# A change to a kernel

A Trainium2 kernel in raw Bass. Each change is traced through the code before it is run; then its result is given, and at the end why.

## The inputs

From the reference program:

~~~python
kernel_name = 'mk_prb_d1_jaxref_r8_68d156'
~~~

The reference program's inputs, by name, type and shape:

~~~text
L0_attn_x: float32 [8, 512, 128]
L0_attn_Wq: float32 [128, 128]
L0_attn_Wv: float32 [128, 128]
L0_attn_Wc: float32 [128, 128]
L0_attn_identity: float32 [128]
L0_attn_W_lh: float32 [128, 128]
L0_attn_W_rh: float32 [128, 128]
L0_ffn_theta: float32 [128, 128]
L0_ffn_phi: float32 [128, 128]
L0_ffn_theta_noise: float32 [128, 128]
L0_ffn_phi_noise: float32 [128, 128]
~~~

## The kernel

This version passes the check below.

~~~python
from contextlib import ExitStack
import math
import concourse.bass as bass
from concourse import mybir
ALU = mybir.AluOpType
ACT = mybir.ActivationFunctionType
F32 = mybir.dt.float32
I32 = mybir.dt.int32
BF16 = mybir.dt.bfloat16
AX = mybir.AxisListType
LN_EPS = 1e-5
RMS_EPS = 1e-6
NORM_EPS = 1e-8
POLAR_ITERS = 12
STEPS = 16
WARM = 4
TOL = 2e-5
FIRST = 4
GUESSES = WARM - 1
TWO_PI_A = 6.28125
TWO_PI_B = 0.0019350051879882812
TWO_PI_C = 2.0 * math.pi - TWO_PI_A - TWO_PI_B
ROUND = 12582912.0
SIN_MAX = 3.1415925
LN_ITER = 1
def bass_layer(nc, x, Wq, Wv, Wc, identity, W_lh, W_rh, theta, phi, theta_noise, phi_noise, out):
    B, T, C = x.shape
    P = C
    NCHUNK = T // STEPS
    GROUPS = B * NCHUNK // P
    GB = B // GROUPS
    TILES = GROUPS * STEPS
    GW = GROUPS * P
    BANK = 512
    BT = BANK // P
    BATCHES = TILES // BT
    XQ = 4
    QS = STEPS // XQ
    FFN_PASSES = 2
    FC = P // FFN_PASSES
    F0 = FIRST * GROUPS
    assert P == 128 and GROUPS == 2 and GB * NCHUNK == P and WARM == FFN_PASSES + 2 and F0 % BT == 0
    DVE_PROJ = [("u", t) for t in range(F0 + BT, TILES)] + [("u", t) for t in range(BT)]
    ACT_PROJ = [("u", t) for t in range(BT, F0)]
    V0 = TILES - F0 - len(ACT_PROJ)
    ACT_PROJ += [("v", t) for t in range(V0)]
    DVE_PROJ += [("v", t) for t in range(V0, TILES)]
    OUT_BATCHES = [(t, BT) for t in range(0, TILES - BT, BT)] + [(t, BT // 2) for t in range(TILES - BT, TILES, BT // 2)]
    BATCH_OF = [(b, t - first, n) for b, (first, n) in enumerate(OUT_BATCHES) for t in range(first, first + n)]
    ctx = ExitStack()
    with ctx:
        def sb(name, shape, dt=F32):
            return ctx.enter_context(nc.sbuf_tensor(name, shape, dt))
        def sem(name):
            return ctx.enter_context(nc.semaphore(name))
        bank = [ctx.enter_context(nc.psum_tensor(f"bank{i}", [P, BANK], F32)) for i in range(8)]
        X = sb("X", [P, GROUPS, STEPS, C])
        XN = sb("XN", [P, GROUPS, STEPS, C])
        XF = sb("XF", [P, GROUPS, STEPS, C])
        OUT = sb("OUT", [P, GROUPS, STEPS, C])
        XNT = sb("XNT", [P, STEPS * GW])
        UT = sb("UT", [P, STEPS * GW])
        VT = sb("VT", [P, STEPS * GW])
        WT = sb("WT", [P, STEPS * GW])
        RT = sb("RT", [P, STEPS * GW])
        EDGE = [sb(f"EDGE{g}", [P, GB, NCHUNK + 1]) for g in range(GROUPS)]
        EDGE_R = [sb(f"EDGE_R{g}", [P, GB, NCHUNK + 1]) for g in range(GROUPS)]
        EDGE_RI = [sb(f"EDGE_RI{g}", [P, GB, NCHUNK + 1]) for g in range(GROUPS)]
        START = [sb(f"START{g}", [P, P]) for g in range(GROUPS)]
        SQ = [sb(f"SQ{g}", [P, P]) for g in range(GROUPS)]
        MIX = [sb(f"MIX{g}", [P, P]) for g in range(GROUPS)]
        Q = [sb(f"Q{g}", [P, P]) for g in range(GROUPS)]
        SQ16 = [sb(f"SQ16_{g}", [P, P], BF16) for g in range(GROUPS)]
        Q16 = [sb(f"Q16_{g}", [P, P], BF16) for g in range(GROUPS)]
        MEAN16 = sb("MEAN16", [P, P], BF16)
        EPS_MEAN16 = sb("EPS_MEAN16", [P, P], BF16)
        ONES16 = sb("ONES16", [P, P], BF16)
        DIFF = [sb(f"DIFF{g}", [P, P]) for g in range(GROUPS)]
        STATS = sb("STATS", [P, TILES, 6])
        MV = sb("MV", [P, TILES, 2])
        SD = sb("SD", [P, TILES])
        RSTD = sb("RSTD", [P, TILES])
        SHIFT = sb("SHIFT", [P, TILES])
        WQ = sb("WQ", [P, P])
        WV = sb("WV", [P, P])
        WC = sb("WC", [P, P])
        WVT = sb("WVT", [P, P])
        WCT = sb("WCT", [P, P])
        MT = sb("MT", [P, P])
        WP = [sb(f"WP{m}", [P, P]) for m in range(2)]
        PX = [sb(f"PX{m}", [P, P]) for m in range(2)]
        PXT = [[sb(f"PXT{m}_{par}", [P, P]) for m in range(2)] for par in range(2)]
        PP = [sb(f"PP{m}", [P, P]) for m in range(2)]
        SSW = sb("SSW", [P, 2])
        NRM = sb("NRM", [P, 2])
        NRE = sb("NRE", [P, 2])
        NRI = sb("NRI", [P, 2])
        ROOT_OF_ONE = sb("ROOT_OF_ONE", [P, 2])
        H0 = sb("H0", [P, 1])
        IDENT = sb("IDENT", [P, P])
        IDENT15 = sb("IDENT15", [P, P])
        ONES_WIDE = sb("ONES_WIDE", [P, BANK])
        ONES = ONES_WIDE[:, 0:P]
        MEAN = sb("MEAN", [P, P])
        EPS_MEAN = sb("EPS_MEAN", [P, P])
        EPS_LN = sb("EPS_LN", [P, 1])
        ANG = sb("ANG", [P, 2, P])
        NOISE = sb("NOISE", [P, 2, P])
        TURN = sb("TURN", [P, 2, P])
        CS = sb("CS", [P, FFN_PASSES, 2, FC])
        RPACK = [sb(f"RPACK{i}", [P, P]) for i in range(2)]
        FSQ = sb("FSQ", [P, 2, 2 * FC])
        FS = sb("FS", [P, 2, FC])
        FR = sb("FR", [P, 2, FC])
        PV = sb("PV", [P, 2, P])
        RINV = sb("RINV", [P, TILES])
        SAMES = sb("SAMES", [1, P])
        SAME = sb("SAME", [1, 1])
        FLAG = sb("FLAG", [1, 2], I32)
        x_view = x.rearrange("(g b) (k j) c -> g (b k) j c", g=GROUPS, j=STEPS)
        out_view = out.rearrange("(g b) (k j) c -> g (b k) j c", g=GROUPS, j=STEPS)
        names = """wp_loaded w_loaded h0_loaded ang_loaded ones_ready consts_ready ident_ready id15_ready
            polar_ss polar_tot polar_nrm polar_inv polar_nre wp_transposed w_transposed wt_copied
            gram_done pp_done next_done px_copied
            stats_done mv_done sd_done rstd_done shift_done xn_dve xn_act xn_pool xt_done xt_copied mt_done mt_copied
            u_done u_copied v_done v_copied ang_sum turn_a turn_b turn_c turn_d cs_done
            ffn_done ffn_sq ffn_sum ffn_root xf_done h0_placed edge_init start_saved
            pv_done pack_init pack_done rt_done rinv_done y_done out_done
            same_done same_tot same_row flag_ready stored""".split()
        S = {n: sem(n) for n in names}
        x_loaded = [sem(f"x_loaded{q}") for q in range(XQ)]
        w_ready = [sem(f"w_ready{g}") for g in range(GROUPS)]
        y_ready = [sem(f"y_ready{g}") for g in range(GROUPS)]
        m_ready = [sem(f"m_ready{g}") for g in range(GROUPS)]
        sq_ready = [sem(f"sq_ready{g}") for g in range(GROUPS)]
        q_ready = [sem(f"q_ready{g}") for g in range(GROUPS)]
        s_ready = [sem(f"s_ready{g}") for g in range(GROUPS)]
        r_ready = [sem(f"r_ready{g}") for g in range(GROUPS)]
        ri_ready = [sem(f"ri_ready{g}") for g in range(GROUPS)]
        pxt_copied = [sem(f"pxt_copied{m}") for m in range(2)]
        same = [sem(f"same{g}") for g in range(GROUPS)]
        OT = PXT[POLAR_ITERS % 2]
        GRAM, NEXT, NEXTT, PRE = bank[0:2], bank[2:4], bank[4:6], bank[6:8]
        Y, SUM, SIDE, ROW_R = bank[0:2], bank[2:4], bank[4:6], bank[6:8]
        def cols(j, g):
            return slice(j * GW + g * P, j * GW + (g + 1) * P)
        def split(ap):
            return ap.rearrange("p (b k) -> p b k", b=GB)
        def edge_new(buf):
            return buf[:, :, 1:NCHUNK + 1]
        def edge_old(buf):
            return buf[:, :, 0:NCHUNK]
        def r_of(j, g):
            return edge_new(EDGE_R[g]) if j == STEPS - 1 else split(RT[:, cols(j, g)])
        def r_before(j, g):
            return r_of(j - 1, g) if j else edge_old(EDGE_R[g])
        def state(j, g):
            return edge_new(EDGE[g]) if j == STEPS - 1 else split(WT[:, cols(j, g)])
        def guess_start(j, g):
            return split(UT[:, cols(j, g)])
        LAGS = 7
        START_AT = (3, 6)
        OUT_AT = (WARM - 1) * TILES
        def done(p, j):
            return p * STEPS + j - FIRST
        def passes(eng, one_pass):
            for p in range(WARM):
                one_pass(p, F0 if p == 0 else 0, p * TILES, 0)
        def more_passes(eng, one_pass):
            eng.wait_ge(S["flag_ready"], 1)
            more = eng.value_load(FLAG[0:1, 0:1], min_val=0, max_val=1)
            with eng.If(more > 0):
                with eng.Fori(WARM, NCHUNK - 1 + GUESSES) as p:
                    one_pass(p, 0, None, 0)
                one_pass(NCHUNK - 1 + GUESSES, 0, OUT_AT, 1)
            eng.end_ifs()
        def slots(n0, at):
            for n in range(n0, TILES + (LAGS if at == OUT_AT else 0)):
                yield n, *divmod(n, GROUPS)
        def side_slot(at, n):
            return -1 if at is None else at + n
        def guess(at):
            return at is not None and at < OUT_AT
        def renewed(at):
            return at is None or at > TILES
        def ri_count(p):
            return p - 1
        def low(at):
            return at is not None and at < 2 * TILES
        def ffn_item(slot, again):
            k = slot - TILES
            return k if 0 <= k < FFN_PASSES * TILES and not again else None
        def out_item(slot, again):
            m = slot - OUT_AT
            return (m, again * TILES + m) if 0 <= m < TILES else (None, None)
        def batch(m, again):
            b, i, n = BATCH_OF[m]
            return again * len(OUT_BATCHES) + b, i, n
        def y_bank(b):
            return (SIDE[0], SIDE[1], ROW_R[1])[b % 3]
        def proj(kind):
            return (MT, UT) if kind == "u" else (WVT, VT)
        block = ctx.enter_context(nc.Block())
        @block.sync
        def _(sp):
            sp.dma_start(WP[0][:, :], W_lh).then_inc(S["wp_loaded"], 16)
            for q in range(XQ):
                for g in range(GROUPS):
                    sp.dma_start(X[:, g, q * QS:(q + 1) * QS, :],
                                 x_view[g, :, q * QS:(q + 1) * QS, :]).then_inc(x_loaded[q], 16)
                if q == 0:
                    for src, dst in ((Wv, WV), (Wc, WC), (Wq, WQ)):
                        sp.dma_start(dst[:, :], src).then_inc(S["w_loaded"], 16)
            def store(t):
                for j in range(QS, STEPS + 1, QS):
                    sp.wait_ge(S["out_done"], t * TILES + j * GROUPS)
                    for g in range(GROUPS):
                        sp.dma_start(out_view[g, :, j - QS:j, :],
                                     OUT[:, g, j - QS:j, :]).then_inc(S["stored"], 16)
                sp.wait_ge(S["stored"], 16 * (t + 1) * XQ * GROUPS)
            store(0)
            sp.wait_ge(S["flag_ready"], 1)
            more = sp.value_load(FLAG[0:1, 0:1], min_val=0, max_val=1)
            with sp.If(more > 0):
                store(1)
            sp.end_ifs()
        @block.gpsimd
        def _(pool):
            pool.memset(IDENT[:, :], 0.0).then_inc(S["ident_ready"], 1)
            pool.wait_ge(S["ident_ready"], 1)
            pool.affine_select(out=IDENT[:, :], in_=IDENT[:, :], compare_op=ALU.not_equal, fill=1.0, base=0,
                               pattern=[[-1, P]], channel_multiplier=1).then_inc(S["ident_ready"], 1)
            for src, dst in ((theta, ANG[:, 0, :]), (phi, ANG[:, 1, :]),
                             (theta_noise, NOISE[:, 0, :]), (phi_noise, NOISE[:, 1, :])):
                pool.dma_start(dst, src).then_inc(S["ang_loaded"], 16)
            pool.dma_start(H0[:, :], identity.rearrange("(c a) -> c a", a=1)).then_inc(S["h0_loaded"], 16)
            for b in range(BATCHES):
                t = b * BT + 3
                j, g = divmod(t, GROUPS)
                pool.wait_ge(S["rstd_done"], b + 1)
                pool.tensor_scalar(XN[:, g, j, :], X[:, g, j, :], MV[:, t, 0:1], RSTD[:, t:t + 1],
                                   ALU.subtract, ALU.mult).then_inc(S["xn_pool"], 1)
            def one_pass(p, n0, at, again):
                if at == OUT_AT:
                    pool.wait_ge(S["v_copied"], len(ACT_PROJ))
                    pool.wait_ge(S["u_copied"], len(DVE_PROJ) + 1)
                for n, j, g in slots(n0, at):
                    if n in START_AT and at == OUT_AT and not again:
                        e = START_AT.index(n)
                        pool.wait_ge(ri_ready[e], ri_count(p))
                        pool.tensor_tensor(split(START[e][:, :]), edge_new(EDGE[e]), edge_new(EDGE_RI[e]),
                                           ALU.mult).then_inc(S["start_saved"], 1)
                    k = ffn_item(side_slot(at, n) - 4, again)
                    if k is not None:
                        pool.wait_ge(S["ffn_root"], k + 1)
                        h, mj, mg = k // TILES, k % TILES // GROUPS, k % GROUPS
                        pool.tensor_tensor(XF[:, mg, mj, h * FC:(h + 1) * FC], X[:, mg, mj, h * FC:(h + 1) * FC],
                                           FR[:, k % 2, :], ALU.add).then_inc(S["xf_done"], 1)
                    m, k = out_item(side_slot(at, n), again)
                    if m is not None:
                        pool.wait_ge(w_ready[g], done(p, j) + 1)
                        if k >= 2:
                            pool.wait_ge(S["y_done"], k - 1)
                        pool.tensor_tensor(split(PV[:, n % 2, :]), split(VT[:, cols(j, g)]), state(j, g),
                                           ALU.mult).then_inc(S["pv_done"], 1)
                    if n < TILES:
                        pool.wait_ge(r_ready[g], done(p, j) + 1)
                        r = r_of(j, g) if j < STEPS - 1 or at == OUT_AT else edge_old(EDGE_R[g])
                        pool.tensor_tensor(split((Q16 if guess(at) else Q)[g][:, :]), r, r,
                                           ALU.mult).then_inc(q_ready[g], 1)
            passes(pool, one_pass)
            more_passes(pool, one_pass)
        @block.scalar
        def _(act):
            act.dma_start(WP[1][:, :], W_rh).then_inc(S["wp_loaded"], 16)
            act.wait_ge(S["ones_ready"], 1)
            act.activation(ROOT_OF_ONE[:, 0:1], ONES_WIDE[:, 0:1], ACT.Sqrt)
            act.wait_ge(S["polar_tot"], 1)
            act.activation(NRM[:, :], PRE[0][:, 0:2], ACT.Sqrt).then_inc(S["polar_nrm"], 1)
            for it in range(POLAR_ITERS):
                if it < POLAR_ITERS - 1:
                    for m in range(2):
                        act.wait_ge(S["next_done"], it * 4 + m + 1)
                        act.copy(PX[m][:, :], NEXT[m][:, 0:P]).then_inc(S["px_copied"], 1)
                    act.wait_ge(S["next_done"], it * 4 + 4)
                    act.copy(PXT[(it + 1) % 2][1][:, :], NEXTT[1][:, 0:P]).then_inc(pxt_copied[1], 1)
                b = it - LN_ITER - 1
                if 0 <= b < BATCHES:
                    act.wait_ge(S["mv_done"], (b + 1) * BT)
                    act.activation(SD[:, b * BT:(b + 1) * BT], MV[:, b * BT:(b + 1) * BT, 1:2], ACT.Sqrt,
                                   bias=EPS_LN[:, :]).then_inc(S["sd_done"], 1)
                b = it - LN_ITER - 2
                if 0 <= b < BATCHES:
                    act.wait_ge(S["shift_done"], b + 1)
                    for t in range(b * BT + 1, b * BT + 3):
                        j, g = divmod(t, GROUPS)
                        act.activation(XN[:, g, j, :], X[:, g, j, :], ACT.Identity, bias=SHIFT[:, t:t + 1],
                                       scale=RSTD[:, t:t + 1]).then_inc(S["xn_act"], 1)
                b = it - LN_ITER - 3
                if 0 <= b < BATCHES:
                    act.wait_ge(S["xt_done"], b + 1)
                    act.copy(XNT[:, b * BANK:(b + 1) * BANK], PRE[b % 2][:, :]).then_inc(S["xt_copied"], 1)
                if it == POLAR_ITERS - 2:
                    act.wait_ge(S["turn_d"], 1)
                    for a in range(2):
                        act.activation(CS[:, :, a, :], ANG[:, a, :].rearrange("p (h c) -> p h c", h=FFN_PASSES),
                                       ACT.Sin).then_inc(S["cs_done"], 1)
            act.activation(ROOT_OF_ONE[:, 1:2], ONES_WIDE[:, 0:1], ACT.Sqrt)
            def side_work(p, slot, again):
                k = slot - 1 - F0
                if 0 <= k < len(ACT_PROJ):
                    kind, t = ACT_PROJ[k]
                    act.wait_ge(S["v_done"], k + 1)
                    act.copy(proj(kind)[1][:, t * P:(t + 1) * P], SIDE[k % 2][:, 0:P]).then_inc(S["v_copied"], 1)
                k = ffn_item(slot - 1, again)
                if k is not None:
                    act.wait_ge(S["ffn_done"], k + 1)
                    if k >= 2:
                        act.wait_ge(S["ffn_sum"], k - 1)
                    act.activation(FSQ[:, k % 2, :], SIDE[k % 2][:, 0:2 * FC], ACT.Square).then_inc(S["ffn_sq"], 1)
                k = ffn_item(slot - 3, again)
                if k is not None:
                    act.wait_ge(S["ffn_sum"], k + 1)
                    if k >= 2:
                        act.wait_ge(S["xf_done"], k - 1)
                    act.activation(FR[:, k % 2, :], FS[:, k % 2, :], ACT.Sqrt).then_inc(S["ffn_root"], 1)
                m, k = out_item(slot - 1, again)
                if m is not None:
                    b, i, _ = batch(m, again)
                    mj, mg = divmod(m, GROUPS)
                    act.wait_ge(r_ready[mg], done(p, mj) + 1)
                    if i == 0 and b >= 2:
                        act.wait_ge(S["rt_done"], b - 1)
                    act.copy(split(RPACK[b % 2][32 * i:32 * i + 1, :]),
                             r_of(mj, mg)[32 * i:32 * i + 1, :, :]).then_inc(S["pack_done"], 1)
            def one_pass(p, n0, at, again):
                for n, j, g in slots(n0, at):
                    if n < TILES:
                        act.wait_ge(w_ready[g], done(p, j) + 1)
                        act.activation(split((SQ16 if low(at) else SQ)[g][:, :]),
                                       guess_start(j, g) if at == 0 and j == FIRST else state(j, g),
                                       ACT.Square).then_inc(sq_ready[g], 1)
                    side_work(p, side_slot(at, n), again)
                    if n < TILES:
                        act.wait_ge(s_ready[g], done(p, j) + 1)
                        act.activation(r_of(j, g), split(SUM[g][:, 0:P]), ACT.Sqrt).then_inc(r_ready[g], 1)
            passes(act, one_pass)
            more_passes(act, one_pass)
        @block.vector
        def _(dve):
            dve.memset(ONES_WIDE[:, :], 1.0).then_inc(S["ones_ready"], 1)
            dve.memset(MEAN[:, :], 1.0 / C).then_inc(S["consts_ready"], 1)
            dve.memset(EPS_MEAN[:, :], RMS_EPS / C).then_inc(S["consts_ready"], 1)
            dve.memset(EPS_LN[:, :], LN_EPS).then_inc(S["consts_ready"], 1)
            dve.memset(MEAN16[:, :], 1.0 / C).then_inc(S["consts_ready"], 1)
            dve.memset(EPS_MEAN16[:, :], RMS_EPS / C).then_inc(S["consts_ready"], 1)
            dve.memset(ONES16[:, :], 1.0).then_inc(S["consts_ready"], 1)
            for g in range(GROUPS):
                dve.memset(EDGE[g][:, :, :], 0.0).then_inc(S["edge_init"], 1)
                dve.memset(EDGE_R[g][:, :, :], 1.0).then_inc(S["edge_init"], 1)
                dve.memset(EDGE_RI[g][:, :, :], 1.0).then_inc(S["edge_init"], 1)
                dve.memset(RPACK[g][:, :], 0.0).then_inc(S["pack_init"], 1)
            dve.wait_ge(S["ident_ready"], 2)
            dve.tensor_scalar(IDENT15[:, :], IDENT[:, :], 1.5, None, ALU.mult).then_inc(S["id15_ready"], 1)
            dve.wait_ge(S["wp_loaded"], 2 * 16)
            for m in range(2):
                dve.tensor_tensor_reduce(out=PP[m][:, :], in0=WP[m][:, :], in1=WP[m][:, :], scale=1.0, scalar=0.0,
                                         op0=ALU.mult, op1=ALU.add,
                                         accum_out=SSW[:, m:m + 1]).then_inc(S["polar_ss"], 1)
            dve.wait_ge(S["polar_nrm"], 1)
            dve.tensor_scalar(NRE[:, :], NRM[:, :], NORM_EPS, None, ALU.add).then_inc(S["polar_nre"], 1)
            dve.wait_ge(S["polar_nre"], 1)
            dve.reciprocal(NRI[:, :], NRE[:, :]).then_inc(S["polar_inv"], 1)
            dve.wait_ge(S["polar_inv"], 1)
            dve.wait_ge(S["wp_transposed"], 1)
            for m in range(2):
                dve.tensor_scalar(PX[m][:, :], WP[m][:, :], NRI[:, m:m + 1], None,
                                  ALU.mult).then_inc(S["px_copied"], 1)
            for m in range(2):
                dve.tensor_scalar(PXT[0][m][:, :], PRE[1][:, m * P:(m + 1) * P], NRI[:, m:m + 1], None,
                                  ALU.mult).then_inc(pxt_copied[m], 1)
            def angles_sum():
                dve.wait_ge(S["ang_loaded"], 4 * 16)
                dve.tensor_tensor(ANG[:, :, :], ANG[:, :, :], NOISE[:, :, :], ALU.add).then_inc(S["ang_sum"], 1)
            def angles_shifted():
                dve.wait_ge(S["ang_sum"], 1)
                dve.tensor_scalar(ANG[:, 0, :], ANG[:, 0, :], math.pi / 2, None, ALU.add).then_inc(S["ang_sum"], 1)
            def turns():
                dve.wait_ge(S["ang_sum"], 2)
                dve.tensor_scalar(TURN[:, :, :], ANG[:, :, :], 0.5 / math.pi, ROUND, ALU.mult,
                                  ALU.add).then_inc(S["turn_a"], 1)
            def turns_rounded():
                dve.wait_ge(S["turn_a"], 1)
                dve.tensor_scalar(TURN[:, :, :], TURN[:, :, :], ROUND, None, ALU.subtract).then_inc(S["turn_b"], 1)
            def turns_off(n, part):
                dve.wait_ge(S["turn_b"], 1)
                if n:
                    dve.wait_ge(S["turn_c"], n)
                dve.scalar_tensor_tensor(out=ANG[:, :, :], in0=TURN[:, :, :], scalar=-part, in1=ANG[:, :, :],
                                         op0=ALU.mult, op1=ALU.add).then_inc(S["turn_c"], 1)
            def angles_clipped():
                dve.wait_ge(S["turn_c"], 3)
                dve.tensor_scalar(ANG[:, :, :], ANG[:, :, :], SIN_MAX, -SIN_MAX, ALU.min,
                                  ALU.max).then_inc(S["turn_d"], 1)
            def place_h0():
                dve.wait_ge(S["h0_loaded"], 16)
                dve.wait_ge(S["edge_init"], 3 * GROUPS)
                for g in range(GROUPS):
                    dve.tensor_scalar(EDGE[g][:, :, 0:1], EDGE[g][:, :, 0:1], H0[:, 0:1], None,
                                      ALU.add).then_inc(S["h0_placed"], 1)
            def weights_transposed():
                dve.wait_ge(S["w_transposed"], 1)
                dve.tensor_copy(WVT[:, :], PRE[1][:, 2 * P:3 * P]).then_inc(S["wt_copied"], 1)
                dve.tensor_copy(WCT[:, :], PRE[1][:, 3 * P:4 * P]).then_inc(S["wt_copied"], 1)
            def row_stats(b, tiles):
                if 0 <= b < BATCHES:
                    dve.wait_ge(x_loaded[b * BT // GROUPS // QS], 16 * GROUPS)
                    for t in range(b * BT, (b + 1) * BT)[tiles]:
                        j, g = divmod(t, GROUPS)
                        dve.bn_stats(STATS[:, t, :], X[:, g, j, :]).then_inc(S["stats_done"], 1)
            def row_mean_var(b):
                if 0 <= b < BATCHES:
                    for t in range(b * BT, (b + 1) * BT):
                        dve.wait_ge(S["stats_done"], t + 1)
                        dve.bn_aggr(MV[:, t, :], STATS[:, t, :]).then_inc(S["mv_done"], 1)
            def row_rstd(b):
                if 0 <= b < BATCHES:
                    dve.wait_ge(S["sd_done"], b + 1)
                    dve.reciprocal(RSTD[:, b * BT:(b + 1) * BT],
                                   SD[:, b * BT:(b + 1) * BT]).then_inc(S["rstd_done"], 1)
            def rows_normalised(b):
                if 0 <= b < BATCHES:
                    dve.wait_ge(S["rstd_done"], b + 1)
                    t = b * BT + 1
                    dve.scalar_tensor_tensor(out=SHIFT[:, t:t + 2], in0=MV[:, t:t + 2, 0], scalar=-1.0,
                                             in1=RSTD[:, t:t + 2], op0=ALU.mult,
                                             op1=ALU.mult).then_inc(S["shift_done"], 1)
                    t = b * BT
                    j, g = divmod(t, GROUPS)
                    dve.tensor_scalar(XN[:, g, j, :], X[:, g, j, :], MV[:, t, 0:1], RSTD[:, t:t + 1],
                                      ALU.subtract, ALU.mult).then_inc(S["xn_dve"], 1)
            dve.wait_ge(S["id15_ready"], 1)
            for it in range(POLAR_ITERS):
                for m in range(2):
                    dve.wait_ge(S["gram_done"], it * 2 + m + 1)
                    dve.scalar_tensor_tensor(out=PP[m][:, :], in0=GRAM[m][:, 0:P], scalar=-0.5,
                                             in1=IDENT15[:, :], op0=ALU.mult, op1=ALU.add).then_inc(S["pp_done"], 1)
                if it == 1:
                    weights_transposed()
                if it == 2:
                    angles_shifted()
                if it == POLAR_ITERS - 3:
                    turns_rounded()
                if it == POLAR_ITERS - 2:
                    turns_off(2, TWO_PI_C)
                row_rstd(it - LN_ITER - 2)
                row_mean_var(it - LN_ITER - 1)
                rows_normalised(it - LN_ITER - 2)
                row_stats(it - LN_ITER, slice(0, 1))
                for m in range(2):
                    last = it == POLAR_ITERS - 1
                    if m == 0 or last:
                        dve.wait_ge(S["next_done"], it * 4 + (m + 1 if last else m + 3))
                        dve.tensor_copy(PXT[(it + 1) % 2][m][:, :],
                                        NEXTT[m][:, 0:P]).then_inc(pxt_copied[m], 1)
                if it == 1:
                    angles_sum()
                if it == 2:
                    turns()
                row_stats(it - LN_ITER, slice(1, BT))
                if it == POLAR_ITERS - 3:
                    turns_off(0, TWO_PI_A)
                    turns_off(1, TWO_PI_B)
                if it == POLAR_ITERS - 2:
                    angles_clipped()
                    place_h0()
            dve.wait_ge(S["mt_done"], 1)
            dve.tensor_copy(MT[:, :], GRAM[0][:, 0:P]).then_inc(S["mt_copied"], 1)
            dve.wait_ge(S["u_done"], 1)
            for g in range(GROUPS):
                dve.tensor_copy(UT[:, cols(FIRST, g)], ROW_R[0][:, g * P:(g + 1) * P]).then_inc(w_ready[g], 1)
            dve.tensor_copy(UT[:, (F0 + GROUPS) * P:(F0 + BT) * P],
                            ROW_R[0][:, GROUPS * P:BT * P]).then_inc(S["u_copied"], 1)
            def edge_inverse(p, g):
                dve.wait_ge(r_ready[g], done(p, 0))
                dve.reciprocal(edge_new(EDGE_RI[g]), edge_new(EDGE_R[g])).then_inc(ri_ready[g], 1)
            def check_stage(p, g, stage):
                if stage == 0:
                    dve.wait_ge(r_ready[g], done(p, STEPS))
                    dve.wait_ge(S["start_saved"], g + 1)
                    dve.tensor_tensor(split(DIFF[g][:, :]), split(START[g][:, :]), edge_new(EDGE_R[g]),
                                      ALU.mult).then_inc(same[g], 1)
                if stage == 1:
                    dve.wait_ge(same[g], 1)
                    dve.wait_ge(w_ready[g], done(p, STEPS))
                    dve.tensor_tensor(split(DIFF[g][:, :]), edge_new(EDGE[g]), split(DIFF[g][:, :]),
                                      ALU.subtract).then_inc(same[g], 1)
                if stage == 2:
                    dve.wait_ge(same[g], 2)
                    dve.tensor_tensor(DIFF[g][:, :], DIFF[g][:, :], DIFF[g][:, :], ALU.mult).then_inc(same[g], 1)
                if stage == 3:
                    dve.wait_ge(same[g], 3)
                    dve.wait_ge(q_ready[g], done(p, STEPS))
                    dve.scalar_tensor_tensor(out=DIFF[g][:, :], in0=Q[g][:, :], scalar=TOL * TOL, in1=DIFF[g][:, :],
                                             op0=ALU.mult, op1=ALU.is_gt).then_inc(S["same_done"], 1)
            def side_work(slot, again):
                k = slot - 2 - F0
                if 0 <= k < len(DVE_PROJ):
                    kind, t = DVE_PROJ[k]
                    dve.wait_ge(S["u_done"], k + 2)
                    dve.tensor_copy(proj(kind)[1][:, t * P:(t + 1) * P],
                                    ROW_R[(k + 1) % 2][:, 0:P]).then_inc(S["u_copied"], 1)
                k = ffn_item(slot - 3, again)
                if k is not None:
                    dve.wait_ge(S["ffn_sq"], k + 1)
                    if k >= 2:
                        dve.wait_ge(S["ffn_root"], k - 1)
                    dve.tensor_tensor(FS[:, k % 2, :], FSQ[:, k % 2, 0:FC], FSQ[:, k % 2, FC:2 * FC],
                                      ALU.add).then_inc(S["ffn_sum"], 1)
                m = slot - 5 - OUT_AT
                if 0 <= m < TILES + LAGS and slot >= OUT_AT:
                    for b, (first, size) in enumerate(OUT_BATCHES):
                        count = again * len(OUT_BATCHES) + b
                        t = m - size + 1
                        if first <= t < first + size:
                            tj, tg = divmod(t, GROUPS)
                            if t == first:
                                dve.wait_ge(S["rinv_done"], count + 1)
                                dve.wait_ge(S["y_done"], again * TILES + first + size)
                            dve.scalar_tensor_tensor(out=OUT[:, tg, tj, :],
                                                     in0=y_bank(count)[:, (t - first) * P:(t - first + 1) * P],
                                                     scalar=RINV[:, t:t + 1], in1=XF[:, tg, tj, :],
                                                     op0=ALU.mult, op1=ALU.add).then_inc(S["out_done"], 1)
                m, _ = out_item(slot - 4, again)
                if m is not None:
                    count, i, size = batch(m, again)
                    if i == size - 1:
                        dve.wait_ge(S["rt_done"], count + 1)
                        dve.reciprocal(RINV[:, m + 1 - size:m + 1], ROW_R[0][:, 0:size]).then_inc(S["rinv_done"], 1)
            def u_ready(p, m):
                for pipe, copied, before in ((DVE_PROJ, "u_copied", 1), (ACT_PROJ, "v_copied", 0)):
                    if ("u", m) in pipe:
                        if (m >= F0) == (p == 0):
                            dve.wait_ge(S[copied], pipe.index(("u", m)) + 1 + before)
                        return
                dve.wait_ge(S["u_copied"], 1)
            def one_pass(p, n0, at, again):
                for n, j, g in slots(n0, at):
                    if at == OUT_AT and not again:
                        if n - TILES in (1, 2):
                            check_stage(p, 0, n - TILES - 1)
                    i = done(p, j)
                    if at in (0, TILES) and n < TILES:
                        u_ready(p, n)
                    if n >= TILES or (at == 0 and j == FIRST):
                        side_work(side_slot(at, n), again)
                    elif j == 0 and renewed(at):
                        edge_inverse(p, g)
                        dve.wait_ge(ri_ready[g], ri_count(p))
                        dve.wait_ge(y_ready[g], i)
                        dve.tensor_tensor(split(MIX[g][:, :]), split(Y[g][:, 0:P]), edge_old(EDGE_RI[g]),
                                          ALU.mult).then_inc(m_ready[g], 1)
                        side_work(side_slot(at, n), again)
                        dve.wait_ge(m_ready[g], i)
                        dve.tensor_tensor(WT[:, cols(j, g)], MIX[g][:, :], UT[:, cols(j, g)],
                                          ALU.add).then_inc(w_ready[g], 1)
                    else:
                        dve.wait_ge(r_ready[g], i)
                        dve.tensor_tensor(split(MIX[g][:, :]), split(UT[:, cols(j, g)]), r_before(j, g),
                                          ALU.mult).then_inc(m_ready[g], 1)
                        side_work(side_slot(at, n), again)
                        dve.wait_ge(y_ready[g], i)
                        dve.wait_ge(m_ready[g], i)
                        if j == STEPS - 1 and at == OUT_AT and not again:
                            dve.wait_ge(S["start_saved"], GROUPS)
                        dve.tensor_tensor(state(j, g), split(MIX[g][:, :]), split(Y[g][:, 0:P]),
                                          ALU.add).then_inc(w_ready[g], 1)
            passes(dve, one_pass)
            for e, stage in ((1, 0), (0, 2), (1, 1), (0, 3), (1, 2), (1, 3)):
                check_stage(WARM - 1, e, stage)
            dve.wait_ge(S["same_tot"], 1)
            dve.tensor_scalar(SAMES[:, :], SUM[1][0:1, 0:P], GROUPS * P - 0.5, None, ALU.is_ge, ALU.add,
                              accum_out=SAME[:, :]).then_inc(S["same_row"], 1)
            dve.wait_ge(S["same_row"], 1)
            dve.tensor_scalar(FLAG[:, 0:1], SAME[:, :], P - 0.5, None, ALU.is_lt).then_inc(S["flag_ready"], 1)
            dve.wait_ge(S["stored"], 16 * XQ * GROUPS)
            more_passes(dve, one_pass)
        @block.tensor
        def _(pe):
            def keep_warm(n):
                for _ in range(n):
                    pe.matmul(bank[0][:, 0:P], ONES[:, :], ONES[:, :], start=True, stop=True)
            pe.wait_ge(S["ones_ready"], 1)
            keep_warm(6)
            pe.wait_ge(S["polar_ss"], 2)
            pe.matmul(PRE[0][:, 0:2], ONES[:, :], SSW[:, :], start=True, stop=True).then_inc(S["polar_tot"], 1)
            pe.wait_ge(S["ident_ready"], 2)
            for m in range(2):
                last = pe.transpose(PRE[1][:, m * P:(m + 1) * P], WP[m][:, :], IDENT[:, :])
            last.then_inc(S["wp_transposed"], 1)
            keep_warm(2)
            def transpose_tiles(b, half):
                if not 0 <= b < BATCHES:
                    return
                if b < 2:
                    pe.wait_ge(S["polar_nrm"], 1)
                    pe.wait_ge(S["wt_copied"], 2)
                else:
                    pe.wait_ge(S["xt_copied"], b - 1)
                for k in range(half * BT // 2, (half + 1) * BT // 2):
                    j, g = divmod(b * BT + k, GROUPS)
                    pe.wait_ge(*((S["xn_dve"], b + 1), (S["xn_act"], 2 * b + 1),
                                 (S["xn_act"], 2 * b + 2), (S["xn_pool"], b + 1))[k])
                    last = pe.transpose(PRE[b % 2][:, k * P:(k + 1) * P], XN[:, g, j, :], IDENT[:, :])
                if half:
                    last.then_inc(S["xt_done"], 1)
            for it in range(POLAR_ITERS):
                for m in range(2):
                    pe.wait_ge(S["px_copied"], it * 2 + m + 1)
                    pe.matmul(GRAM[m][:, 0:P], PX[m][:, :], PX[m][:, :], start=True,
                              stop=True).then_inc(S["gram_done"], 1)
                if it == 1:
                    pe.wait_ge(S["w_loaded"], 3 * 16)
                    for i, w in enumerate((WV, WC)):
                        last = pe.transpose(PRE[1][:, (2 + i) * P:(3 + i) * P], w[:, :], IDENT[:, :])
                    last.then_inc(S["w_transposed"], 1)
                transpose_tiles(it - LN_ITER - 3, 0)
                for m in range(2):
                    pe.wait_ge(pxt_copied[m], it + 1)
                    pe.wait_ge(S["pp_done"], it * 2 + m + 1)
                    if it < POLAR_ITERS - 1:
                        pe.matmul(NEXT[m][:, 0:P], PXT[it % 2][m][:, :], PP[m][:, :], start=True,
                                  stop=True).then_inc(S["next_done"], 1)
                for m in range(2):
                    pe.matmul(NEXTT[m][:, 0:P], PP[m][:, :], PXT[it % 2][m][:, :], start=True,
                              stop=True).then_inc(S["next_done"], 1)
                transpose_tiles(it - LN_ITER - 3, 1)
            for m in range(2):
                pe.wait_ge(pxt_copied[m], POLAR_ITERS + 1)
            pe.matmul(GRAM[0][:, 0:P], WQ[:, :], OT[1][:, :], start=True, stop=True).then_inc(S["mt_done"], 1)
            for b in range(POLAR_ITERS - LN_ITER - 3, BATCHES):
                transpose_tiles(b, 0)
                transpose_tiles(b, 1)
            pe.wait_ge(S["mt_copied"], 1)
            pe.wait_ge(S["xt_copied"], BATCHES)
            pe.matmul(ROW_R[0][:, :], MT[:, :], XNT[:, F0 * P:F0 * P + BANK], start=True, stop=True).then_inc(S["u_done"], 1)
            pe.wait_ge(S["cs_done"], 2)
            pe.wait_ge(S["h0_placed"], GROUPS)
            def side_work(p, slot, again):
                k = slot - F0
                if 0 <= k < len(ACT_PROJ):
                    kind, t = ACT_PROJ[k]
                    if k >= 2:
                        pe.wait_ge(S["v_copied"], k - 1)
                    pe.matmul(SIDE[k % 2][:, 0:P], proj(kind)[0][:, :], XNT[:, t * P:(t + 1) * P],
                              start=True, stop=True).then_inc(S["v_done"], 1)
                if 0 <= k < len(DVE_PROJ):
                    kind, t = DVE_PROJ[k]
                    if k >= 1:
                        pe.wait_ge(S["u_copied"], k)
                    pe.matmul(ROW_R[(k + 1) % 2][:, 0:P], proj(kind)[0][:, :], XNT[:, t * P:(t + 1) * P],
                              start=True, stop=True).then_inc(S["u_done"], 1)
                k = ffn_item(slot, again)
                if k is not None:
                    h, m = divmod(k, TILES)
                    if k == 0:
                        pe.wait_ge(S["v_copied"], len(ACT_PROJ))
                    if k >= 2:
                        pe.wait_ge(S["ffn_sq"], k - 1)
                    pe.matmul(SIDE[k % 2][:, 0:2 * FC].rearrange("r (a c) -> r a c", a=2),
                              XNT[:, m * P:(m + 1) * P], CS[:, h, :, :],
                              start=True, stop=True).then_inc(S["ffn_done"], 1)
                m, k = out_item(slot - 1, again)
                if m is not None:
                    b, i, _ = batch(m, again)
                    if k == 0:
                        pe.wait_ge(S["ffn_sq"], FFN_PASSES * TILES)
                        pe.wait_ge(S["u_copied"], len(DVE_PROJ) + 1)
                    if i == 0 and b >= 3:
                        first, size = OUT_BATCHES[(b - 3) % len(OUT_BATCHES)]
                        pe.wait_ge(S["out_done"], (b - 3) // len(OUT_BATCHES) * TILES + first + size)
                    pe.wait_ge(S["pv_done"], k + 1)
                    pe.matmul(y_bank(b)[:, i * P:(i + 1) * P], PV[:, m % 2, :], WCT[:, :],
                              start=True, stop=True).then_inc(S["y_done"], 1)
                m, k = out_item(slot - 2, again)
                if m is not None:
                    b, i, size = batch(m, again)
                    if i == size - 1:
                        pe.wait_ge(S["pack_init"], 2)
                        pe.wait_ge(S["pack_done"], k + 1)
                        if b:
                            pe.wait_ge(S["rinv_done"], b)
                        pe.matmul(ROW_R[0][:, 0:size], RPACK[b % 2][:, :], IDENT[:, 0:32 * size:32],
                                  start=True, stop=True).then_inc(S["rt_done"], 1)
            def one_pass(p, n0, at, again):
                for n, j, g in slots(n0, at):
                    if n < TILES:
                        pe.wait_ge(w_ready[g], done(p, j) + 1)
                        start = at == 0 and j == FIRST
                        w = guess_start(j, g) if start else edge_old(EDGE[g]) if j == STEPS - 1 else state(j, g)
                        pe.matmul(split(Y[g][:, 0:P]), OT[0][:, :], w, start=True,
                                  stop=True).then_inc(y_ready[g], 1)
                        ones = start or (j == 0 and renewed(at))
                        if not start:
                            pe.wait_ge(q_ready[g], done(p, j))
                        if guess(at):
                            q, eps_mean = ONES16[:, :] if ones else Q16[g][:, :], EPS_MEAN16
                        else:
                            q, eps_mean = ONES if ones else Q[g][:, :], EPS_MEAN
                        sq, mean = (SQ16[g], MEAN16) if low(at) else (SQ[g], MEAN)
                        pe.matmul(SUM[g][:, 0:P], eps_mean[:, :], q, start=True, stop=False)
                        pe.wait_ge(sq_ready[g], done(p, j) + 1)
                        pe.matmul(SUM[g][:, 0:P], mean[:, :], sq[:, :], start=False,
                                  stop=True).then_inc(s_ready[g], 1)
                    side_work(p, side_slot(at, n), again)
            passes(pe, one_pass)
            pe.wait_ge(S["same_done"], GROUPS)
            pe.matmul(SUM[1][:, 0:P], ONES[:, :], DIFF[0][:, :], start=True, stop=False)
            pe.matmul(SUM[1][:, 0:P], ONES[:, :], DIFF[1][:, :], start=False, stop=True).then_inc(S["same_tot"], 1)
            more_passes(pe, one_pass)
_INS = ['L0_attn_x', 'L0_attn_Wq', 'L0_attn_Wv', 'L0_attn_Wc', 'L0_attn_identity', 'L0_attn_W_lh', 'L0_attn_W_rh',
        'L0_ffn_theta', 'L0_ffn_phi', 'L0_ffn_theta_noise', 'L0_ffn_phi_noise']
_OUTS = [((8, 512, 128), 'float32')]
def kernel(**inputs):
    import numpy as _np
    import concourse.bacc as _bacc
    from concourse import mybir as _mybir
    from concourse.bass_utils import run_bass_kernel_spmd as _run
    nc = _bacc.Bacc("TRN2", target_bir_lowering=False, num_devices=1)
    arrays, args = {}, []
    for name in _INS:
        a = _np.ascontiguousarray(inputs[name])
        arrays[f"in_{name}_dram"] = a
        args.append(nc.dram_tensor(f"in_{name}_dram", a.shape, _mybir.dt.from_np(a.dtype), kind="ExternalInput").ap())
    for i, (shape, dtype) in enumerate(_OUTS):
        dt = _mybir.dt.from_np(_np.dtype(dtype))
        args.append(nc.dram_tensor(f"out_{i}_dram", shape, dt, kind="ExternalOutput").ap())
    bass_layer(nc, *args)
    r = _run(nc, [arrays], core_ids=[0])
    return r.results[0]["out_0_dram"]
~~~

## The check

Each version is built for the chip and then run in the instruction-level simulator with its race detector on. The run must end, and the outputs must be finite and agree with the reference within bounds. A version can fail by a data race, a semaphore race, a deadlock, NaN or inf, wrong values, a read of memory that it has not written, or a refusal by the build. The simulator fills memory that was never written with NaN and refuses most reads of bytes that still belong to an earlier tile. The race detector takes semaphore waits and drains, with what follows from them, as order. Queue order serves between TensorE's matmuls and transposes, except in the row-tile case below; on another engine it does not order a compute instruction's write after an earlier compute instruction's read, whatever the distance. It also counts as data races, when nothing orders them, two engines on one PSUM bank and 32-partition quadrant, reads included; two matmuls from different row tiles of one tiling mode into one bank and quadrant; and two Pool instructions in which different Q7 cores both read or both write the same 16 partitions, the cores being counted from each operand's start partition. A wait on an engine's compute instruction covers its earlier compute instructions. Most reads of SBUF or PSUM bytes last written under another tensor's name are refused, padding included.

## Change 1, to the kernel above

~~~diff
--- before.py
+++ after.py
@@ -35,6 +35,7 @@
     BT = BANK // P
     BATCHES = TILES // BT
     XQ = 4
+    STORES = ((0, 4), (4, 8), (8, 12), (12, 14), (14, 16))
     QS = STEPS // XQ
     FFN_PASSES = 2
     FC = P // FFN_PASSES
@@ -76,6 +77,7 @@
         EPS_MEAN16 = sb("EPS_MEAN16", [P, P], BF16)
         ONES16 = sb("ONES16", [P, P], BF16)
         DIFF = [sb(f"DIFF{g}", [P, P]) for g in range(GROUPS)]
+        STAYED = [sb(f"STAYED{g}", [P, P], BF16) for g in range(GROUPS)]
         STATS = sb("STATS", [P, TILES, 6])
         MV = sb("MV", [P, TILES, 2])
         SD = sb("SD", [P, TILES])
@@ -122,7 +124,7 @@
         names = """wp_loaded w_loaded h0_loaded ang_loaded ones_ready consts_ready ident_ready id15_ready
             polar_ss polar_tot polar_nrm polar_inv polar_nre wp_transposed w_transposed wt_copied
             gram_done pp_done next_done px_copied
-            stats_done mv_done sd_done rstd_done shift_done xn_dve xn_act xn_pool xt_done xt_copied mt_done mt_copied
+            stats_done mv_done sd_done rstd_done shift_done xn_dve xn_act xn_pool xt_done xt_copied xt_last_copied mt_done mt_copied
             u_done u_copied v_done v_copied ang_sum turn_a turn_b turn_c turn_d cs_done
             ffn_done ffn_sq ffn_sum ffn_root xf_done h0_placed edge_init start_saved
             pv_done pack_init pack_done rt_done rinv_done y_done out_done
@@ -158,7 +160,7 @@
             return edge_new(EDGE[g]) if j == STEPS - 1 else split(WT[:, cols(j, g)])
         def guess_start(j, g):
             return split(UT[:, cols(j, g)])
-        LAGS = 7
+        LAGS = 5
         START_AT = (3, 6)
         OUT_AT = (WARM - 1) * TILES
         def done(p, j):
@@ -196,6 +198,11 @@
         def batch(m, again):
             b, i, n = BATCH_OF[m]
             return again * len(OUT_BATCHES) + b, i, n
+        OUT_TILES = {}
+        for first, size in OUT_BATCHES:
+            for i in range(size):
+                ready = first + size - 1 + 5
+                OUT_TILES.setdefault(ready + (i if ready < TILES else i // 2), []).append(first + i)
         def y_bank(b):
             return (SIDE[0], SIDE[1], ROW_R[1])[b % 3]
         def proj(kind):
@@ -212,12 +219,12 @@
                     for src, dst in ((Wv, WV), (Wc, WC), (Wq, WQ)):
                         sp.dma_start(dst[:, :], src).then_inc(S["w_loaded"], 16)
             def store(t):
-                for j in range(QS, STEPS + 1, QS):
-                    sp.wait_ge(S["out_done"], t * TILES + j * GROUPS)
+                for first, last in STORES:
+                    sp.wait_ge(S["out_done"], t * TILES + last * GROUPS)
                     for g in range(GROUPS):
-                        sp.dma_start(out_view[g, :, j - QS:j, :],
-                                     OUT[:, g, j - QS:j, :]).then_inc(S["stored"], 16)
-                sp.wait_ge(S["stored"], 16 * (t + 1) * XQ * GROUPS)
+                        sp.dma_start(out_view[g, :, first:last, :],
+                                     OUT[:, g, first:last, :]).then_inc(S["stored"], 16)
+                sp.wait_ge(S["stored"], 16 * (t + 1) * len(STORES) * GROUPS)
             store(0)
             sp.wait_ge(S["flag_ready"], 1)
             more = sp.value_load(FLAG[0:1, 0:1], min_val=0, max_val=1)
@@ -297,14 +304,13 @@
                         act.activation(XN[:, g, j, :], X[:, g, j, :], ACT.Identity, bias=SHIFT[:, t:t + 1],
                                        scale=RSTD[:, t:t + 1]).then_inc(S["xn_act"], 1)
                 b = it - LN_ITER - 3
-                if 0 <= b < BATCHES:
+                if 0 <= b < BATCHES - 1:
                     act.wait_ge(S["xt_done"], b + 1)
                     act.copy(XNT[:, b * BANK:(b + 1) * BANK], PRE[b % 2][:, :]).then_inc(S["xt_copied"], 1)
                 if it == POLAR_ITERS - 2:
                     act.wait_ge(S["turn_d"], 1)
-                    for a in range(2):
-                        act.activation(CS[:, :, a, :], ANG[:, a, :].rearrange("p (h c) -> p h c", h=FFN_PASSES),
-                                       ACT.Sin).then_inc(S["cs_done"], 1)
+                    act.activation(CS[:, :, :, :], ANG[:, :, :].rearrange("p a (h c) -> p h a c", h=FFN_PASSES),
+                                   ACT.Sin).then_inc(S["cs_done"], 1)
             act.activation(ROOT_OF_ONE[:, 1:2], ONES_WIDE[:, 0:1], ACT.Sqrt)
             def side_work(p, slot, again):
                 k = slot - 1 - F0
@@ -476,6 +482,8 @@
                     place_h0()
             dve.wait_ge(S["mt_done"], 1)
             dve.tensor_copy(MT[:, :], GRAM[0][:, 0:P]).then_inc(S["mt_copied"], 1)
+            dve.wait_ge(S["xt_done"], BATCHES)
+            dve.tensor_copy(XNT[:, (BATCHES - 1) * BANK:], PRE[(BATCHES - 1) % 2][:, :]).then_inc(S["xt_last_copied"], 1)
             dve.wait_ge(S["u_done"], 1)
             for g in range(GROUPS):
                 dve.tensor_copy(UT[:, cols(FIRST, g)], ROW_R[0][:, g * P:(g + 1) * P]).then_inc(w_ready[g], 1)
@@ -501,7 +509,7 @@
                 if stage == 3:
                     dve.wait_ge(same[g], 3)
                     dve.wait_ge(q_ready[g], done(p, STEPS))
-                    dve.scalar_tensor_tensor(out=DIFF[g][:, :], in0=Q[g][:, :], scalar=TOL * TOL, in1=DIFF[g][:, :],
+                    dve.scalar_tensor_tensor(out=STAYED[g][:, :], in0=Q[g][:, :], scalar=TOL * TOL, in1=DIFF[g][:, :],
                                              op0=ALU.mult, op1=ALU.is_gt).then_inc(S["same_done"], 1)
             def side_work(slot, again):
                 k = slot - 2 - F0
@@ -517,20 +525,15 @@
                         dve.wait_ge(S["ffn_root"], k - 1)
                     dve.tensor_tensor(FS[:, k % 2, :], FSQ[:, k % 2, 0:FC], FSQ[:, k % 2, FC:2 * FC],
                                       ALU.add).then_inc(S["ffn_sum"], 1)
-                m = slot - 5 - OUT_AT
-                if 0 <= m < TILES + LAGS and slot >= OUT_AT:
-                    for b, (first, size) in enumerate(OUT_BATCHES):
-                        count = again * len(OUT_BATCHES) + b
-                        t = m - size + 1
-                        if first <= t < first + size:
-                            tj, tg = divmod(t, GROUPS)
-                            if t == first:
-                                dve.wait_ge(S["rinv_done"], count + 1)
-                                dve.wait_ge(S["y_done"], again * TILES + first + size)
-                            dve.scalar_tensor_tensor(out=OUT[:, tg, tj, :],
-                                                     in0=y_bank(count)[:, (t - first) * P:(t - first + 1) * P],
-                                                     scalar=RINV[:, t:t + 1], in1=XF[:, tg, tj, :],
-                                                     op0=ALU.mult, op1=ALU.add).then_inc(S["out_done"], 1)
+                for t in OUT_TILES.get(slot - OUT_AT, ()):
+                    count, i, size = batch(t, again)
+                    tj, tg = divmod(t, GROUPS)
+                    if i == 0:
+                        dve.wait_ge(S["rinv_done"], count + 1)
+                        dve.wait_ge(S["y_done"], again * TILES + t + size)
+                    dve.scalar_tensor_tensor(out=OUT[:, tg, tj, :], in0=y_bank(count)[:, i * P:(i + 1) * P],
+                                             scalar=RINV[:, t:t + 1], in1=XF[:, tg, tj, :],
+                                             op0=ALU.mult, op1=ALU.add).then_inc(S["out_done"], 1)
                 m, _ = out_item(slot - 4, again)
                 if m is not None:
                     count, i, size = batch(m, again)
@@ -583,13 +586,13 @@
                               accum_out=SAME[:, :]).then_inc(S["same_row"], 1)
             dve.wait_ge(S["same_row"], 1)
             dve.tensor_scalar(FLAG[:, 0:1], SAME[:, :], P - 0.5, None, ALU.is_lt).then_inc(S["flag_ready"], 1)
-            dve.wait_ge(S["stored"], 16 * XQ * GROUPS)
+            dve.wait_ge(S["stored"], 16 * len(STORES) * GROUPS)
             more_passes(dve, one_pass)
         @block.tensor
         def _(pe):
             def keep_warm(n):
                 for _ in range(n):
-                    pe.matmul(bank[0][:, 0:P], ONES[:, :], ONES[:, :], start=True, stop=True)
+                    pe.matmul(bank[1][:, 0:P], ONES[:, :], ONES[:, :], start=True, stop=True)
             pe.wait_ge(S["ones_ready"], 1)
             keep_warm(6)
             pe.wait_ge(S["polar_ss"], 2)
@@ -641,10 +644,12 @@
             for b in range(POLAR_ITERS - LN_ITER - 3, BATCHES):
                 transpose_tiles(b, 0)
                 transpose_tiles(b, 1)
+            keep_warm(5)
             pe.wait_ge(S["mt_copied"], 1)
-            pe.wait_ge(S["xt_copied"], BATCHES)
+            pe.wait_ge(S["xt_copied"], BATCHES - 1)
             pe.matmul(ROW_R[0][:, :], MT[:, :], XNT[:, F0 * P:F0 * P + BANK], start=True, stop=True).then_inc(S["u_done"], 1)
-            pe.wait_ge(S["cs_done"], 2)
+            pe.wait_ge(S["cs_done"], 1)
+            pe.wait_ge(S["xt_last_copied"], 1)
             pe.wait_ge(S["h0_placed"], GROUPS)
             def side_work(p, slot, again):
                 k = slot - F0
@@ -715,8 +720,8 @@
                     side_work(p, side_slot(at, n), again)
             passes(pe, one_pass)
             pe.wait_ge(S["same_done"], GROUPS)
-            pe.matmul(SUM[1][:, 0:P], ONES[:, :], DIFF[0][:, :], start=True, stop=False)
-            pe.matmul(SUM[1][:, 0:P], ONES[:, :], DIFF[1][:, :], start=False, stop=True).then_inc(S["same_tot"], 1)
+            pe.matmul(SUM[1][:, 0:P], ONES16[:, :], STAYED[0][:, :], start=True, stop=False)
+            pe.matmul(SUM[1][:, 0:P], ONES16[:, :], STAYED[1][:, :], start=False, stop=True).then_inc(S["same_tot"], 1)
             more_passes(pe, one_pass)
 _INS = ['L0_attn_x', 'L0_attn_Wq', 'L0_attn_Wv', 'L0_attn_Wc', 'L0_attn_identity', 'L0_attn_W_lh', 'L0_attn_W_rh',
         'L0_ffn_theta', 'L0_ffn_phi', 'L0_ffn_theta_noise', 'L0_ffn_phi_noise']
~~~

### Trace

1. Hunks in order.
- `STORES` replaces the equal quarters of the output store.
- `STAYED0/1`: new bf16 [128,128] SBUF tensors.
- `xt_last_copied`: new semaphore.
- `LAGS` goes from 7 to 5.
- `OUT_TILES` maps a slot to output tiles.
- `store(t)` uses `STORES`; the `stored` total changes.
- ACT drops XNT copy b=7 and fuses two Sin calls into one, so `cs_done` reaches 1.
- DVE copies the last XNT batch from `PRE[1]` (bank 7).
- Stage 3 writes `STAYED` instead of `DIFF`.
- DVE output loop is rewritten on `OUT_TILES`.
- DVE's `stored` wait is rescaled.
- `keep_warm` writes bank 1; there are 5 more matmuls after the `mt_done` one.
- PE waits change: `xt_copied` 7, `cs_done` 1, `xt_last_copied` 1.
- The final SUM[1] matmuls take bf16 operands.

2. Constants: GROUPS=2, TILES=32, BT=4, BATCHES=8, F0=8, OUT_AT=96. `OUT_BATCHES` is (0,4),(4,4),…,(24,4),(28,2),(30,2), nine batches.

3. `OUT_TILES`. First batch: ready = 0+3+5 = 8, so tiles 0..3 go at 8,9,10,11. Batch 20: ready 28, tiles at 28..31. Batch 24: ready 32, not below TILES, so tiles 24,25 at 32 and 26,27 at 33. Batch 28: ready 34, both tiles at 34. Batch 30: ready 36, both at 36. All 32 tiles occur once, in rising order. Does `LAGS = 5` reach slot 36? `range(n0, 37)` ends at 36, so yes. Other late users: the reciprocal for m=31 at slot 35, PE's row transpose at 33, PE's Y matmul and ACT's pack at 32, and `check_stage` at 33 and 34. None is cut off.

4. Could the lookup fire outside the output pass? `slot - OUT_AT` is at most 95-96 = -1 for at = 64, and -97 for at = None. No key is negative. It also fires in the repeat pass, where `again` is 1 and at is OUT_AT, as needed.

5. Are an output's inputs ready? The reciprocal of batch 24 is issued at slot 27+4 = 31 and its tiles start at 32; batch 28's at 33 against 34; batch 30's at 35 against 36. At i == 0 the code waits `rinv_done` count+1 and `y_done` t+size with t = first, which covers the later tiles too. XF: the last FFN add on Pool is slot 99, that is n=3, issued before that slot's PV multiply; `y_done` 4 rests on `pv_done` 4, and a wait on an engine's compute instruction covers its earlier compute instructions. Closed.

6. Is a Y bank reused too early, or does PE starve? PE at b>=3 waits `out_done` for batch b-3. b=3 starts at PE slot 13 and needs 4, given at DVE slots 8..11. b=7 (slot 29) needs 20, given by slot 27. b=8 (slot 31) needs 24, and tile 23 is at DVE slot 31. That DVE `side_work` comes before its `y_ready` wait and needs no later PE work, so no cycle exists. In the repeat, b=9 needs 28, b=10 needs 30 and b=11 needs 32. Since tiles now finish in index order, each count names exactly the tiles intended. DVE slots 32 to 36 need `y_done` 28, 30, 32 and `rt_done` 7, 8, 9, which PE issues by slot 33. No deadlock.

7. Stores. Thresholds `last * GROUPS` are 8, 16, 24, 28, 32. With in-order completion, 28 means tiles 0..27, which is j 0..13, matching (12,14) as the fourth range; 32 covers (14,16). Five ranges times two groups times 16 = 160 increments; SP waits 160*(t+1), DVE waits 160. Only full totals are awaited on `stored`, so shared DMA increments cannot satisfy a wait early. DVE rewrites OUT and RINV only after 160, which itself follows every `out_done`. The second store follows the first's full wait. Closed.

8. Last XNT batch. Transposes run at b = it-4, so b=7 is at it=11 and `range(8, 8)` afterwards is empty. Its transposes wait `xt_copied` 6, which covers ACT's b=5 read of bank 7. ACT's copies now end at b=6, giving `xt_copied` 7. DVE waits `xt_done` 8, then reads all of bank 7 into columns 3584..4095: 512 columns on both sides, fp32, and DVE may read PSUM.

9. Does PE touch bank 7 or those columns too soon? The first u matmul writes `ROW_R[0]`, bank 6, whose last reader was ACT's b=6 copy, awaited by `xt_copied` 7. It reads XNT columns 1024..1535, batch 2. The first write of bank 7 is DVE_PROJ k=0, `ROW_R[1]`, after `wait_ge(S["xt_last_copied"], 1)`. Every later XNT read is also behind that wait. DVE needs only `mt_done` and `xt_done`, both issued by PE before it waits on `mt_copied`, so no cycle. Did the dropped ACT copy carry another order? ACT's last reads of NEXT and NEXTT (banks 2, 3, 5) are at it=10, covered by `px_copied` and `pxt_copied` waits at it=11. Closed.

10. `keep_warm` in bank 1. The early calls precede the first GRAM matmul on the same queue, and no other engine reads bank 1 then. The new five follow the last GRAM[1]; its reader is DVE's PP at it=11, and PE waited `pp_done` 24 before the last NEXTT matmuls. Meanwhile DVE reads bank 0 for MT and bank 7. Bank 0 would have collided; bank 1 does not. Y[1] is written later by PE in order.

11. Fused Sin. Output CS is [128, h, a, 64], contiguous; the input is ANG with free steps h:64, a:128, c:1. Partition plus three free dims fits the 4-D operand layout in the Trainium skill's SBUF page. Element (h,a,c) gets ANG[a, 64h+c], as the two calls gave. It waits `turn_d`; one increment meets `cs_done` 1.

12. `STAYED`. DVE writes 1.0 or 0.0, exact in bf16, after `same[g]` 3 and the Q wait. PE waits `same_done` 2, then multiplies bf16 by bf16 into fp32 PSUM; each column sums to at most 256, exactly, against the threshold 255.5. ONES16 was memset on DVE before `h0_placed`, which PE awaited. SUM[1]'s last ACT read precedes `r_ready`, which stage 0 on DVE awaited. No other code reads stage 3's old DIFF result. The growth is 512 bytes a partition in a kernel of about 180 KiB against 208.

13. Weighing: no fault was found. The riskiest new access is DVE's read of bank 7 beside PE's projections, closed by PE's `wait_ge(S["xt_last_copied"], 1)`; next is the 28-tile store threshold, closed by the index order of `OUT_TILES`. The forecast is that the version passes.

Verdict before the run: it passes the check (chance of passing: 93 in 100).

### Result

The version passed the check.

## Why change 1 passed

A near version failed with a data race:

~~~text
RaceCondition: Single-core race (core 0)
READ(OUT) without proper synchronization with prior op WRITE(OUT) which is DVE instruction #547, but this READ is only synchronized with DVE instructions through #546. The current op is SDMA packets on HWDGE queue of SP (qSPDynamicHW) engines 0,1,2,3,4,5,6,7,8,9,10,11,12,13,14,15 (#19 on engine 0).
[cut]
~~~

From that version to this one (the hunks that bear on the fault; one other is left out):

~~~diff
--- before.py
+++ after.py
@@ -199,4 +199,9 @@
             b, i, n = BATCH_OF[m]
             return again * len(OUT_BATCHES) + b, i, n
+        OUT_TILES = {}
+        for first, size in OUT_BATCHES:
+            for i in range(size):
+                ready = first + size - 1 + 5
+                OUT_TILES.setdefault(ready + (i if ready < TILES else i // 2), []).append(first + i)
         def y_bank(b):
             return (SIDE[0], SIDE[1], ROW_R[1])[b % 3]
@@ -521,18 +526,13 @@
                     dve.tensor_tensor(FS[:, k % 2, :], FSQ[:, k % 2, 0:FC], FSQ[:, k % 2, FC:2 * FC],
                                       ALU.add).then_inc(S["ffn_sum"], 1)
-                m = slot - 5 - OUT_AT
-                if 0 <= m < TILES + LAGS and slot >= OUT_AT:
-                    for b, (first, size) in enumerate(OUT_BATCHES):
-                        count = again * len(OUT_BATCHES) + b
-                        t = m - size + 1
-                        if first <= t < first + size:
-                            tj, tg = divmod(t, GROUPS)
-                            if t == first:
-                                dve.wait_ge(S["rinv_done"], count + 1)
-                                dve.wait_ge(S["y_done"], again * TILES + first + size)
-                            dve.scalar_tensor_tensor(out=OUT[:, tg, tj, :],
-                                                     in0=y_bank(count)[:, (t - first) * P:(t - first + 1) * P],
-                                                     scalar=RINV[:, t:t + 1], in1=XF[:, tg, tj, :],
-                                                     op0=ALU.mult, op1=ALU.add).then_inc(S["out_done"], 1)
+                for t in OUT_TILES.get(slot - OUT_AT, ()):
+                    count, i, size = batch(t, again)
+                    tj, tg = divmod(t, GROUPS)
+                    if i == 0:
+                        dve.wait_ge(S["rinv_done"], count + 1)
+                        dve.wait_ge(S["y_done"], again * TILES + t + size)
+                    dve.scalar_tensor_tensor(out=OUT[:, tg, tj, :], in0=y_bank(count)[:, i * P:(i + 1) * P],
+                                             scalar=RINV[:, t:t + 1], in1=XF[:, tg, tj, :],
+                                             op0=ALU.mult, op1=ALU.add).then_inc(S["out_done"], 1)
                 m, _ = out_item(slot - 4, again)
                 if m is not None:
~~~

The easiest place to break was the store of the fourth range. SP waits for `out_done` 28 and then reads `OUT` for j 12 and 13, which are tiles 24 to 27. A count of 28 names those tiles only if they are among DVE's first 28 increments, as they are when DVE finishes tiles in index order. `ready + (i if ready < TILES else i // 2)` secures that: tiles 24, 25 at slot 32, 26, 27 at 33, 28, 29 at 34, and 30, 31 at 36.

The near version has the same `STORES` but the removed loop. There `t = m - size + 1` puts a tile of a four-tile batch at m = t + 3 and a tile of a two-tile batch at m = t + 1. At m = 29 it issues tiles 26 and 28, at m = 30 tiles 27 and 29. The 28th increment is therefore tile 28's, and tile 27 is the next DVE instruction. The message fits: the read is covered through #546 and the write is #547, likely tile 27.

The original kernel has that order too. Its thresholds 8, 16, 24 and 32 protected it, because tiles 0 to 23 finish in order and 32 means all.

The deciding rule comes from the code and the message: a semaphore count raised by one engine's compute instructions covers its compute instructions issued up to that increment, not tile numbers.

On a chip. No chip run of this version is shown, and a pass in the simulator leaves that open.

The trace in hindsight. Steps 3 and 7 decided it: step 3 lists the slots and step 7 shows that 28 means tiles 0 to 27, with step 6 noting that tiles "now finish in index order". The trace ranked the 28-tile threshold second, behind DVE's read of bank 7, and did not work out the old order that would have broken it.

Recounted: the output slots, the store total of 160, the copied columns 3584 to 4095, `pp_done` 24 and the 512 bytes of `STAYED` all hold. The pass settles in the simulator the doubts about bank 7, the shorter `LAGS` and the fused Sin. The repeat pass, argued in steps 4, 6 and 7, is not shown to have run.

To carry over. When a store's threshold moves to a count inside a group of output batches of unequal size, list the order in which the tiles are issued and check that every tile that the store reads is among the first N increments.
